# A change to a kernel

A Trainium2 kernel in raw Bass. Each change is traced through the code before it is run; then its result is given, and at the end why.

## The kernel

This version passes the check below. Parts that the changes do not touch are left out, as marked.

~~~python
from contextlib import ExitStack
import concourse.bass as bass
from concourse import mybir
F32 = mybir.dt.float32
BF16 = mybir.dt.bfloat16
ALU = mybir.AluOpType
ACT = mybir.ActivationFunctionType
X_AXIS = mybir.AxisListType.X
P = 128
BATCH, SEQ, D = 2, 2048, 128
TOK = BATCH * SEQ
TILES = TOK // P
CHUNK = 512
CHUNKS = TOK // CHUNK
TPC = CHUNK // P
HEADS = 16
DK = D // HEADS
PAIRS = HEADS // 2
FEAT = 64
EXPERTS = 8
LN_EPS = 1e-5
EPS = 1e-6
PARTS = 3
# ... lines 24 to 29 stand in the diff
    pass
class Step:
    def __init__(self, turn, per_turn, number):
        self.turn, self.per_turn, self.number = turn, per_turn, number
    def __add__(self, n):
        return Step(self.turn, self.per_turn, self.number + n)
    def at(self, each, more):
        constant = self.number * each + more
        return constant if self.turn is None else self.turn * (self.per_turn * each) + constant
def bc(ap, shape):
# ... lines 40 to 46 stand in the diff
                for semaphore in taken:
                    pool.sem_clear(semaphore)
# ... lines 49 to 55 stand in the diff
    with ExitStack() as ctx:
        cleared = stage_semaphores(k, ctx, "consts_")("cleared")
        block = ctx.enter_context(nc.Block())
        @block.gpsimd
        def _(pool):
            pool.memset(k.ident[:, :], 0.0).then_inc(cleared, 1)
# ... lines 62 to 74 stand in the diff
            n += 2
            for part in range(PARTS):
                pool.affine_select(out=k.expert_rows[:, :, :], in_=k.expert_rows[:, :, :],
                                   compare_op=ALU.not_equal, fill=1.0, base=-EXPERTS * part,
                                   pattern=[[-1, EXPERTS], [0, P]], channel_multiplier=1).then_inc(cleared, 1)
                n += 1
                pool.wait_ge(cleared, n)
            for group in range(4):
                head = group % 2
                cols = k.sum_parity[:, 9 * head:9 * head + 9]
                pool.affine_select(out=cols, in_=cols, compare_op=ALU.not_equal, fill=1.0, base=-32 * group,
                                   pattern=[[-1, 9]], channel_multiplier=1).then_inc(cleared, 1)
                n += 1
                pool.wait_ge(cleared, n)
            pool.memset(k.pair_mask[0:FEAT, 0:DK], 1.0).then_inc(cleared, 1)
            pool.wait_ge(cleared, n + 1)
            pool.memset(k.pair_mask[FEAT:P, DK:2 * DK], 1.0).then_inc(cleared, 1)
# ... lines 92 to 104 stand in the diff
        summed, centred, squared, varred, rooted, scaled, normed, turned, evacuated = (
            sem(n) for n in ("summed", "centred", "squared", "varred", "rooted", "scaled", "normed",
                             "turned", "evacuated"))
        block = ctx.enter_context(nc.Block())
        if x_dram is not None:
            x_tiles = x_dram.rearrange("b (t p) d -> p (b t) d", p=P)
            @block.sync
            def _(sp):
                for g in range(GROUPS):
                    sp.dma_start(x[:, g * GT:(g + 1) * GT, :], x_tiles[:, g * GT:(g + 1) * GT, :]).then_inc(x_in[g], 16)
                k.load_weights(sp)
        def tiles(g):
            return slice(g * GT, (g + 1) * GT)
        @block.vector
        def _(dve):
            def centre(g):
                if x_dram is not None:
                    dve.wait_ge(x_in[g], 16)
                nc.vector.tensor_reduce(total[:, tiles(g)], x[:, tiles(g), :], X_AXIS, ALU.add).then_inc(summed, 1)
                dve.wait_ge(summed, 2 * g + 1)
                nc.vector.tensor_scalar(mean[:, tiles(g)], total[:, tiles(g)], 1.0 / D, None, ALU.mult).then_inc(summed, 1)
                dve.wait_ge(summed, 2 * g + 2)
                nc.vector.tensor_tensor(xc[:, tiles(g), :], x[:, tiles(g), :],
                                        bc(mean[:, tiles(g)].unsqueeze(2), [P, GT, D]), ALU.subtract).then_inc(centred, 1)
            def variance(g):
                dve.wait_ge(squared, g + 1)
                nc.vector.tensor_reduce(total[:, tiles(g)], sq[:, tiles(g), :], X_AXIS, ALU.add).then_inc(varred, 1)
                dve.wait_ge(varred, 2 * g + 1)
                nc.vector.tensor_scalar(var[:, tiles(g)], total[:, tiles(g)], 1.0 / D, LN_EPS, ALU.mult, ALU.add).then_inc(varred, 1)
                dve.wait_ge(rooted, g + 1)
                nc.vector.reciprocal(rstd[:, tiles(g)], root[:, tiles(g)]).then_inc(scaled, 1)
# ... lines 136 to 141 left out
        def _(pool):
            for g in range(GROUPS):
                pool.wait_ge(scaled, g + 1)
                nc.gpsimd.tensor_tensor(sq[:, tiles(g), :], xc[:, tiles(g), :],
                                        bc(rstd[:, tiles(g)].unsqueeze(2), [P, GT, D]), ALU.mult).then_inc(normed, 1)
        @block.scalar
        def _(act):
            def square(g):
                act.wait_ge(centred, g + 1)
                nc.scalar.activation(sq[:, tiles(g), :], xc[:, tiles(g), :], ACT.Square).then_inc(squared, 1)
            square(0)
            for g in range(GROUPS):
                if g + 1 < GROUPS:
                    square(g + 1)
                act.wait_ge(varred, 2 * g + 2)
                nc.scalar.activation(root[:, tiles(g)], var[:, tiles(g)], ACT.Sqrt).then_inc(rooted, 1)
            for c in range(CHUNKS):
                act.wait_ge(turned, c + 1)
                nc.scalar.activation(xnT[:, c * CHUNK:(c + 1) * CHUNK], bank[:, c % 8, :], ACT.Copy).then_inc(evacuated, 1)
        @block.tensor
        def _(pe):
            for c in range(CHUNKS):
                pe.wait_ge(normed, c // 2 + 1)
                for t in range(TPC):
                    mm = nc.tensor.transpose(bank[:, c % 8, t * P:(t + 1) * P], sq[:, c * TPC + t, :], k.ident[:, :])
                mm.then_inc(turned, 1)
def linear_attention(k, w, sT):
    nc = k.nc
    xnT, bank = k.xnT, k.bank
    FR = 8
    with ExitStack() as ctx:
        sem = stage_semaphores(k, ctx, "la_")
        sb = lambda name, shape: ctx.enter_context(nc.sbuf_tensor(f"la_{name}", shape, F32))
# ... lines 175 to 185 left out
            sem(n) for n in ("cleared", "q_ready", "k_ready", "v_ready", "q_out", "k_out", "v_out", "feat_ready",
                             "feat_out", "feat_used", "kv_out", "kvT_ready", "weights_out",
                             "den_step", "out_ready", "s_ready", "s_out"))
        block = ctx.enter_context(nc.Block())
        CB = CHUNKS // BATCH
        NF = 2 * TPC * CB
        Q_BANK, K_BANK, V_BANK, F_BANK, KV_BANK, T_BANK = 0, 1, 2, 3, 5, 7
        NUM_BANK, DEN_BANK, S_BANK = (0, 2), (1, 7), 5
# ... lines 194 to 196 left out
        def _(pool):
            pool.memset(v[:, :, :, :], 0.0).then_inc(cleared, 1)
            pool.wait_ge(cleared, 1)
            pool.memset(v[:, :, :, 2 * DK:2 * DK + 1], 1.0).then_inc(cleared, 1)
            pool.memset(num_w[:, :, :], 0.0).then_inc(cleared, 1)
            pool.memset(den_w[:, :, :], 0.0).then_inc(cleared, 1)
# ... lines 203 to 285 left out
        def _(act):
            k.wait_weights(act)
            for b in range(BATCH):
                for c in range(CB):
                    n = CB * b + c
                    act.wait_ge(q_ready, n + 1)
                    nc.scalar.activation(qT[:, n * CHUNK:(n + 1) * CHUNK], bank[:, Q_BANK, :], ACT.Identity,
                                         bias=w.bq[:, :]).then_inc(q_out, 1)
                    act.wait_ge(k_ready, n + 1)
                    nc.scalar.activation(kT[:, n * CHUNK:(n + 1) * CHUNK], bank[:, K_BANK, :], ACT.Identity,
                                         bias=w.bk[:, :]).then_inc(k_out, 1)
                act.wait_ge(feat_used, 2 * NF * b + NF)
                nc.scalar.activation(kvT[:, :, :], bank[:, KV_BANK:KV_BANK + 2, 0:P], ACT.Copy).then_inc(kv_out, 1)
                for c in range(CB):
                    n = CB * b + c
                    act.wait_ge(s_ready, n + 1)
                    nc.scalar.activation(sT[:, n * CHUNK:(n + 1) * CHUNK], bank[:, S_BANK + n % 2, :], ACT.Identity,
                                         bias=w.bo[:, :]).then_inc(s_out, 1)
        @block.vector
        def _(dve):
# ... lines 306 to 324 left out
            for b in range(BATCH):
# ... lines 326 to 335 left out
                turned = bank[:, T_BANK, 0:2 * P].rearrange("p (j e) -> p j e", e=32)
# ... lines 337 to 345 left out
def gates(k, tag, Wg, gT, gTf, bg=None, top=2):
    nc = k.nc
    bank, xnT = k.bank, k.xnT
    with ExitStack() as ctx:
        sem = stage_semaphores(k, ctx, f"{tag}_")
        sb = lambda name, shape, dt=F32: ctx.enter_context(nc.sbuf_tensor(f"{tag}_{name}", shape, dt))
        p = sb("probs", [P, TILES, EXPERTS])
        left = sb("left", [P, TILES, EXPERTS])
        hot = sb("hot", [P, TILES, EXPERTS])
        mask = sb("mask", [P, TILES, EXPERTS])
        one = sb("one", [P, TILES])
        col = sb("col", [P, EXPERTS])
        parts = sb("parts", [P, TILES, PARTS * EXPERTS], BF16)
        scored, stepped, exped, exp_ready, sum_ready, sum_done, gates_ready, turned, taken = (
            sem(n) for n in ("scored", "stepped", "exped", "exp_ready", "sum_ready", "sum_done", "gates_ready",
                             "turned", "taken"))
        block = ctx.enter_context(nc.Block())
        wide = [P, TILES, EXPERTS]
        LOGIT, SUM, TURN = 0, 1, 2
        per = 1024 // P
        @block.tensor
        def _(pe):
            k.wait_late(pe)
            for t in range(TILES):
                mm = nc.tensor.matmul(bank[:, LOGIT, t * EXPERTS:(t + 1) * EXPERTS], xnT[:, t * P:(t + 1) * P], Wg[:, :],
                                      start=True, stop=True)
            mm.then_inc(scored, 1)
            if top == 1:
                pe.wait_ge(sum_ready, 1)
                nc.tensor.matmul(bank[:, SUM, 0:EXPERTS], k.ones[:, :], col[:, :], start=True, stop=True).then_inc(sum_done, 1)
            pe.wait_ge(gates_ready, 1)
            for t in range(TILES):
                out = bank[:, TURN + t // per, :].bitcast(BF16)[0:PARTS * EXPERTS, (t % per) * P:(t % per + 1) * P]
                mm = nc.tensor.transpose(out, parts[:, t, :], k.identb[:, :])
                if t % per == per - 1:
                    mm.then_inc(turned, 1)
        @block.scalar
        def _(act):
            act.wait_ge(exp_ready, 1)
            nc.scalar.activation(p[:, :, :], left[:, :, :], ACT.Exp).then_inc(exped, 1)
            for n in range(TILES // per):
                act.wait_ge(turned, n + 1)
                src = bank[:, TURN + n, :].bitcast(BF16)[0:PARTS * EXPERTS, :]
                nc.scalar.activation(gT[:, n * per * P:(n + 1) * per * P], src, ACT.Copy).then_inc(taken, 1)
                if gTf is not None:
                    nc.scalar.activation(gTf[:, n * per * P:(n + 1) * per * P], src, ACT.Copy).then_inc(taken, 1)
        @block.vector
        def _(dve):
            n = 0
            def step(ins):
                nonlocal n
                ins.then_inc(stepped, 1)
                n += 1
                dve.wait_ge(stepped, n)
            tt, ts, red = nc.vector.tensor_tensor, nc.vector.tensor_scalar, nc.vector.tensor_reduce
            spread = lambda a: bc(a.unsqueeze(2), wide)
            k.wait_late(dve)
            dve.wait_ge(scored, 1)
# ... lines 404 to 408 left out
            tt(left[:, :, :], logits, spread(one[:, :]), ALU.subtract).then_inc(exp_ready, 1)
            dve.wait_ge(exped, 1)
# ... lines 411 to 427 left out
            if top == 1:
                red(col[:, :], p[:, :, :].rearrange("p t e -> p e t"), X_AXIS, ALU.add).then_inc(sum_ready, 1)
                dve.wait_ge(sum_done, 1)
                step(ts(col[:, :], bank[:, SUM, 0:EXPERTS], EPS, None, ALU.add))
                step(nc.vector.reciprocal(col[:, :], col[:, :]))
                step(tt(p[:, :, :], p[:, :, :], bc(col[:, :].unsqueeze(1), wide), ALU.mult))
                step(ts(p[:, :, :], p[:, :, :], float(TOK), None, ALU.mult))
            part = lambda i: parts[:, :, i * EXPERTS:(i + 1) * EXPERTS]
            step(nc.vector.tensor_copy(part(0), p[:, :, :]))
# ... lines 437 to 442 stand in the diff
    HB = hidden // P
    K = EXPERTS * HB
    R = 4
    with ExitStack() as ctx:
        sem = stage_semaphores(k, ctx, f"{tag}_")
        sb = lambda name, shape, dt=F32: ctx.enter_context(nc.sbuf_tensor(f"{tag}_{name}", shape, dt))
        gs = sb("gate", [P, 2, CHUNK])
        hs = sb("hidden", [P, R, CHUNK])
        hg = sb("gated", [P, R, CHUNK])
        g_ready, g_out, h_ready, h_out, hg_out, hg_used, y_out = (
            sem(n) for n in ("g_ready", "g_out", "h_ready", "h_out", "hg_out", "hg_used", "y_out"))
        block = ctx.enter_context(nc.Block())
        G_BANK, H_BANK, Y_BANK = (1, 2), (3, 4, 5, 7), 6
# ... lines 456 to 458 left out
        def _(pe):
            k.wait_late(pe)
            with pe.Fori(0, CHUNKS, 1) as i:
                x_in = xnT[:, bass.ds(i * CHUNK, CHUNK)]
                def second(n):
                    if n == 0:
                        pe.wait_ge(y_out, i + Y_FREE)
# ... lines 466 to 469 left out
                    mm = nc.tensor.matmul(bank[:, Y_BANK, :], W2[:, n, :], hg[:, n % R, :],
                                          start=(n == 0 and b2 is None), stop=(n == K - 1))
                    mm.then_inc(hg_used, 1)
                for n in range(K):
                    e, hb = n // HB, n % HB
                    if hb == 0:
                        pe.wait_ge(g_out, i * EXPERTS + (e - 1 + G_FREE))
                    pe.wait_ge(h_out, i * K + (n - R + 1 + H_FREE))
                    nc.tensor.matmul(bank[:, H_BANK[n % R], :], W1[:, n * P:(n + 1) * P], x_in,
                                     start=True, stop=True).then_inc(h_ready, 1)
# ... lines 480 to 487 left out
        def _(act):
            k.wait_late(act)
            act.sem_inc(g_out, G_FREE)
            act.sem_inc(h_out, H_FREE)
            act.sem_inc(y_out, Y_FREE)
            with act.Fori(0, CHUNKS, 1) as i:
                for n in range(K):
# ... lines 495 to 501 left out
                    if b1 is None:
                        ins = nc.scalar.activation(hs[:, n % R, :], bank[:, H_BANK[n % R], :], ACT.Relu)
                    else:
                        ins = nc.scalar.activation(hs[:, n % R, :], bank[:, H_BANK[n % R], :], ACT.Relu, bias=b1[:, n:n + 1])
# ... lines 506 to 509 left out
        def _(dve):
            dve.sem_inc(hg_out, HG_FREE)
            with dve.Fori(0, CHUNKS, 1) as i:
                for n in range(K):
                    e = n // HB
                    dve.wait_ge(g_out, i * EXPERTS + (e + 1 + G_FREE))
                    dve.wait_ge(h_out, i * K + (n + 1 + H_FREE))
                    dve.wait_ge(hg_used, i * K + (n - R + 1 + USED_FREE))
                    nc.vector.tensor_tensor(hg[:, n % R, :], hs[:, n % R, :], gs[:, e % 2, :], ALU.mult).then_inc(hg_out, 1)
        @block.gpsimd
        def _(pool):
            pool.sem_inc(hg_used, USED_FREE)
def add_gated(k, sT, gT):
    nc = k.nc
    bank = k.bank
    with ExitStack() as ctx:
        sem = stage_semaphores(k, ctx, "add_")
        product, turned, added = sem("product"), sem("turned"), sem("added")
        block = ctx.enter_context(nc.Block())
        @block.vector
        def _(dve):
            for c in range(CHUNKS + 1):
                if c < CHUNKS:
                    at = slice(c * CHUNK, (c + 1) * CHUNK)
                    nc.vector.tensor_tensor(sT[:, at], sT[:, at], gT[:, at], ALU.mult).then_inc(product, 1)
                if c:
                    dve.wait_ge(turned, c)
                    x = k.x[:, (c - 1) * TPC:c * TPC, :].rearrange("p t d -> p (t d)")
                    nc.vector.tensor_tensor(x, x, bank[:, (c - 1) % 8, :], ALU.add).then_inc(added, 1)
        @block.tensor
        def _(pe):
            for c in range(CHUNKS):
                pe.wait_ge(product, c + 1)
                for t in range(TPC):
                    at = (c * TPC + t) * P
                    mm = nc.tensor.transpose(bank[:, c % 8, t * P:(t + 1) * P], sT[:, at:at + P], k.ident[:, :])
                mm.then_inc(turned, 1)
# ... lines 547 to 551 left out
    bank, xnT = k.bank, k.xnT
    NG = SEQ // CHUNK
    with ExitStack() as ctx:
        sem = stage_semaphores(k, ctx, f"op{b}_")
        sb = lambda name, shape, dt=F32: ctx.enter_context(nc.sbuf_tensor(f"op{b}_{name}", shape, dt))
# ... lines 557 to 560 left out
        total, root, rstd = (st[:, i] for i in range(3))
# ... lines 562 to 564 left out
            sem(n) for n in ("cleared", "projected", "squared", "stat", "rooted", "scaled", "weighted", "roped",
                             "cast1", "left1", "cast2", "split_ready", "v_out", "turned", "taken_a", "taken_d"))
        block = ctx.enter_context(nc.Block())
        proj = bank[:, 0:TPC, :]
        qk_psum = [proj[:, :, i * D:(i + 1) * D].rearrange("p t (h e) -> p t h e", e=DK) for i in range(2)]
        flat = lambda t, i: t[:, i].rearrange("p t h e -> p (t h) e")
# ... lines 571 to 703 left out
def softmax_attention(k, b, QT, KT, V, attn):
    nc = k.nc
    bank = k.bank
# ... lines 707 to 710 left out
    R = 3
    PR = 8
    S_BANK, M_BANK, O_BANK, T_BANK = 0, 3, 6, 7
    AHEAD = 20
    SHIFTS_AFTER = 6
    with ExitStack() as ctx:
        sem = stage_semaphores(k, ctx, f"at{b}_")
        sb = lambda name, shape, dt=F32: ctx.enter_context(nc.sbuf_tensor(f"at{b}_{name}", shape, dt))
# ... lines 719 to 721 left out
        probs = sb("probs", [P, PR, CHUNK])
        tops = sb("tops", [P, 2, 2 * TPC, QC])
        neg = sb("neg", [P, 2 * TPC])
        left = sb("left", [P, 2, 2 * TPC])
# ... lines 726 to 730 left out
            sem(n) for n in ("cleared", "copy_allowed", "q_loaded", "k_loaded", "v_loaded", "m_ready", "m_out", "neg_ready",
                             "shift_step", "shift_ready", "shiftT_ready", "shift_in", "s_ready", "p_ready", "p_used",
                             "sums_out", "turned", "inv_ready", "attn_out", "pair_done"))
        block = ctx.enter_context(nc.Block())
# ... lines 735 to 737 left out
        ahead.turn = None
# ... lines 739 to 767 left out
            def load(pair, par):
                before_copy()
                chosen = lambda t, rows: t[rows, bass.ds(pair.at(1, 0), 1), :].rearrange("p a t -> p (a t)")
                nc.gpsimd.tensor_copy(queries[par][:, :], chosen(QT, slice(0, P))).then_inc(q_loaded, 1)
                pool.wait_ge(q_loaded, pair.at(1, 1))
                for h in range(2):
                    rows = slice(h * HEAD_ROWS, (h + 1) * HEAD_ROWS)
                    before_copy()
                    nc.gpsimd.tensor_copy(keys[par][h][rows, :], chosen(KT, rows)).then_inc(k_loaded, 1)
                    pool.wait_ge(k_loaded, pair.at(2, h + 1))
                before_copy()
                for h in range(2):
                    src = V[:, :, bass.ds(pair.at(2 * DK, h * DK), DK)]
                    nc.gpsimd.tensor_copy(values[par][:, :, h, 0:DK], src).then_inc(v_loaded, 1)
# ... lines 782 to 814 left out
        def _(pe):
# ... lines 816 to 858 left out
            def pair_steps(pair, chunk, par, final):
                for c in range(QC):
# ... lines 861 to 893 left out
                    for t in range(TPC):
                        mm = nc.tensor.matmul(bank[:, T_BANK, 256 + 18 * t:256 + 18 * (t + 1)], sumsT[:, t * P:(t + 1) * P],
# ... lines 896 to 903 left out
        def _(act):
            def take_shifts(m, par, c):
                act.wait_ge(shiftT_ready, m.at(1, 1))
                for h in range(2):
                    rows = slice(h * HEAD_ROWS + SHIFT, h * HEAD_ROWS + SHIFT + PARTS)
                    nc.scalar.activation(queries[par][rows, c * CHUNK:(c + 1) * CHUNK],
                                         bank[rows, T_BANK, 0:CHUNK // 2].bitcast(BF16), ACT.Copy).then_inc(shift_in, 1)
            def exponential(n, s):
# ... lines 912 to 914 left out
                nc.scalar.activation(probs[:, s % PR, :], bank[:, S_BANK + s % R, :], ACT.Exp).then_inc(p_ready, 1)
# ... lines 916 to 918 left out
            def pair_steps(pair, chunk, par, final):
                for c in range(QC):
# ... lines 921 to 929 left out
                    nc.scalar.activation(sumsT[:, :], bank[:, O_BANK, :], ACT.Copy).then_inc(sums_out, 1)
            turns(act, pair_steps)
        @block.vector
        def _(dve):
            TAKEN = AHEAD + G
            def maxima(m, of):
# ... lines 936 to 939 left out
                if of[-1] == S - 1:
# ... lines 941 to 943 left out
                    nc.vector.tensor_reduce(neg[:, :], tops[:, m.number % 2], X_AXIS, ALU.max, negate=True).then_inc(neg_ready, 1)
            maxima(Step(None, 0, 0), range(S))
            maxima(Step(None, 0, 1), range(TAKEN))
            def pair_steps(pair, chunk, par, final):
                for c in range(QC):
                    n = chunk + c
                    if not (final and c == QC - 1):
                        maxima(n + 1, range(TAKEN, S))
                    if not (final and c >= QC - 2):
                        maxima(two_on(n), range(TAKEN))
                    dve.wait_ge(turned, n.at(1, 1))
                    sums = bank[:, T_BANK, 256:256 + 18 * TPC].rearrange("p (t h e) -> p t h e", h=2, e=DK + 1)
                    nc.vector.reciprocal(inv[:, :].rearrange("p (t h) -> p t h", h=2), sums[:, :, :, DK]).then_inc(inv_ready, 1)
                    dve.wait_ge(inv_ready, n.at(1, 1))
                    to = attn[:, c * TPC:(c + 1) * TPC, bass.ds(pair.at(2 * DK, 0), 2 * DK)]
                    nc.vector.tensor_tensor(to.rearrange("p t (h e) -> p t h e", h=2), sums[:, :, :, 0:DK],
# ... lines 960 to 966 stand in the diff
    with ExitStack() as ctx:
        sem = stage_semaphores(k, ctx, f"fin{b}_")
# ... lines 969 to 1012 stand in the diff
                sp.wait_ge(added, c + 1)
                t0 = (b * NG + c) * TPC
                sp.dma_start(out_tiles[:, t0:t0 + TPC, :], k.x[:, t0:t0 + TPC, :]).then_inc(stored, 16)
            sp.wait_ge(stored, 16 * NG)
def build(nc, a, out):
    with ExitStack() as whole:
        def sb(ctx, name, shape, dt=F32):
            return ctx.enter_context(nc.sbuf_tensor(name, shape, dt))
        k, w = Core(), Core()
        k.nc = nc
        k.whole = whole
        k.bank = whole.enter_context(nc.psum_tensor("bank", [P, 8, CHUNK], F32))
        k.x = sb(whole, "x", [P, TILES, D])
        k.xnT = sb(whole, "xnT", [P, TOK])
        k.ident = sb(whole, "ident", [P, P])
        k.identb = sb(whole, "identb", [P, P], BF16)
        k.ones = sb(whole, "ones", [P, P])
        k.expert_rows = sb(whole, "expert_rows", [PARTS * EXPERTS, EXPERTS, P], BF16)
        k.sum_parity = sb(whole, "sum_parity", [P, 18])
        k.pair_mask = sb(whole, "pair_mask", [P, 2 * DK])
        k.weight_rank = sb(whole, "weight_rank", [P, EXPERTS])
        w.wqkv = sb(whole, "wqkv", [P, 3 * D])
        w.woT = sb(whole, "woT", [P, D])
        w.norm_w = sb(whole, "norm_w", [P, 2, DK])
        w.cos = sb(whole, "cos", [P, TPC, DK // 2])
        w.sin = sb(whole, "sin", [P, TPC, DK // 2])
        w.Wg1 = sb(whole, "Wg1", [P, EXPERTS])
# ... lines 1040 to 1046 stand in the diff
        W11 = sb(second, "W11", [P, EXPERTS * hidden1])
        W21 = sb(second, "W21", [P, n1, D])
        first = ExitStack()
        w.Wq, w.Wk, w.Wv = (sb(first, n, [P, D]) for n in ("Wq", "Wk", "Wv"))
        w.Wo = sb(first, "Wo", [P, 2, D])
        w.rw = sb(first, "rw", [P, HEADS * FEAT])
        w.bq, w.bk, w.bo = (sb(first, n, [P, 1]) for n in ("bq", "bk", "bo"))
        w.bv = sb(first, "bv", [P, D])
        Wg0 = sb(first, "Wg0", [P, EXPERTS])
        W10 = sb(first, "W10", [P, EXPERTS * hidden0])
        W20 = sb(first, "W20", [P, n0, D])
        b10 = sb(first, "b10", [P, n0])
        b20 = sb(first, "b20", [PARTS * EXPERTS, D])
        sT = sb(first, "sT", [P, TOK])
        column = lambda v: v.rearrange("(p o) -> p o", o=1)
        spread = lambda v: v.rearrange("(o n) -> o n", o=1).partition_broadcast(P)
# ... lines 1063 to 1068 left out
        late_loads = [(Wg0[:, :], a["L0_ffn_Wg"]),
                      (W10[:, :].rearrange("p (e h) -> p e h", e=EXPERTS), a["L0_ffn_W1"].rearrange("e d h -> d e h")),
                      (W20[:, :, :], a["L0_ffn_W2"].rearrange("e (b p) d -> p (e b) d", p=P)),
                      (b10[:, :], a["L0_ffn_b1T"])]
        late_loads += [(b20[EXPERTS * i:EXPERTS * (i + 1), :], a["L0_ffn_b2"]) for i in range(PARTS)]
        late_loads += [(w.Wg1[:, :], a["L1_ffn_Wg"]), (w.bg1[:, :], spread(a["L1_ffn_bg"])),
                       (w.wqkv[:, 0:D], a["L1_attn_wqT"]), (w.wqkv[:, D:2 * D], a["L1_attn_wkT"]),
                       (w.wqkv[:, 2 * D:3 * D], a["L1_attn_wvT"]), (w.woT[:, :], a["L1_attn_woT"]),
                       (w.norm_w[:, 0, :], spread(a["L1_attn_q_norm_w"])), (w.norm_w[:, 1, :], spread(a["L1_attn_k_norm_w"])),
# ... lines 1078 to 1089 stand in the diff
        k.wait_weights = lambda eng: eng.wait_ge(early, 16 * len(early_loads))
        k.wait_late = lambda eng: eng.wait_ge(late, 16 * len(late_loads))
        k.clear = [(w.rw[:, :], 0.0), (w.Wo[:, :, :], 0.0), (w.cos[:, :, :], 1.0), (w.sin[:, :, :], 0.0)]
        constants(k)
        normalise(k, "ln0", a["L0_attn_x"])
        linear_attention(k, w, sT)
        with ExitStack() as ctx:
# ... lines 1097 to 1110 stand in the diff
                QT = sb(ctx, f"QT{b}", [P, PAIRS, SEQ], BF16)
                KT = sb(ctx, f"KT{b}", [P, PAIRS, SEQ], BF16)
                V = sb(ctx, f"V{b}", [P, SEQ // P, D])
# ... lines 1114 to 1120 stand in the diff
    import concourse.bacc as _bacc
    from concourse import mybir as _mybir
    from concourse.bass_utils import run_bass_kernel_spmd as _run
    nc = _bacc.Bacc("TRN2", target_bir_lowering=False, num_devices=1)
    arrays, args = {}, {}
    for name, a in inputs.items():
        a = _np.asarray(a)
        if name in _TURNED:
            name, a = _TURNED[name], a.T
# ... lines 1130 to 1134 left out
    out = nc.dram_tensor("out_dram", (BATCH, SEQ, D), F32, kind="ExternalOutput").ap()
# ... lines 1136 to 1138 left out
~~~

## The check

Each version is built for the chip and then run in the instruction-level simulator with its race detector on. The run must end, and the outputs must be finite and agree with the reference within bounds. A version can fail by a data race, a semaphore race, a deadlock, NaN or inf, wrong values, a read of memory that it has not written, or a refusal by the build. The simulator fills memory that was never written with NaN and refuses most reads of bytes that still belong to an earlier tile.

## Change 1, to the kernel above

~~~diff
--- before.py
+++ after.py
@@ -24,6 +24,8 @@
 GROUPS = 4
 GT = TILES // GROUPS
 ROPE = 508
+SLOT_TILES = TILES + EXPERTS - 1
+SLOTS = SLOT_TILES * P
 HEAD_ROWS = 64
 SHIFT = 32
 class Core:
@@ -40,7 +42,9 @@
     return ap.to_broadcast(shape)
 def stage_semaphores(k, ctx, stage):
     nc, taken = k.nc, []
-    def clear():
+    def clear(failed, *_):
+        if failed:
+            return
         with nc.Block() as block:
             @block.gpsimd
             def _(pool):
@@ -49,7 +53,7 @@
     def sem(name):
         taken.append(ctx.enter_context(nc.semaphore(stage + name)))
         return taken[-1]
-    ctx.callback(clear)
+    ctx.push(clear)
     return sem
 def constants(k):
     nc = k.nc
@@ -62,13 +66,19 @@
             pool.memset(k.identb[:, :], 0.0).then_inc(cleared, 1)
             pool.memset(k.expert_rows[:, :, :], 0.0).then_inc(cleared, 1)
             pool.memset(k.ones[:, :], 1.0)
+            pool.memset(k.before[:, :], 1.0).then_inc(cleared, 1)
+            pool.memset(k.zeros[:, :], 0.0).then_inc(k.zeros_ready, 1)
+            pool.iota(k.number[:, :], [[1, SLOT_TILES]], base=0, channel_multiplier=0, allow_small_or_imprecise_dtypes=True)
+            pool.iota(k.tile_start[:, :], [[P, TILES]], base=0, channel_multiplier=0, allow_small_or_imprecise_dtypes=True)
             for ap, value in k.clear:
                 pool.memset(ap, value)
             pool.memset(k.sum_parity[:, :], 0.0).then_inc(cleared, 1)
             pool.memset(k.pair_mask[:, :], 0.0).then_inc(cleared, 1)
             pool.memset(k.weight_rank[:, :], 0.0).then_inc(cleared, 1)
-            n = 6
+            n = 7
             pool.wait_ge(cleared, n)
+            pool.affine_select(out=k.before[:, :], in_=k.before[:, :], compare_op=ALU.is_ge, fill=0.0, base=-1,
+                               pattern=[[1, P]], channel_multiplier=-1)
             for m in (k.ident, k.identb):
                 pool.affine_select(out=m[:, :], in_=m[:, :], compare_op=ALU.not_equal, fill=1.0, base=0,
                                    pattern=[[-1, P]], channel_multiplier=1).then_inc(cleared, 1)
@@ -92,13 +102,13 @@
             pool.wait_ge(cleared, n + 2)
             for e in range(EXPERTS):
                 pool.memset(k.weight_rank[:, e:e + 1], float(EXPERTS - e))
-def normalise(k, tag, x_dram=None):
+def normalise(k, tag, x_dram=None, rows=None):
     nc = k.nc
     x, xnT, bank = k.x, k.xnT, k.bank
     with ExitStack() as ctx:
         sem = stage_semaphores(k, ctx, f"{tag}_")
         xc = ctx.enter_context(nc.sbuf_tensor(f"{tag}_centred", [P, TILES, D], F32))
-        sq = ctx.enter_context(nc.sbuf_tensor(f"{tag}_squares", [P, TILES, D], F32))
+        sq = rows if rows is not None else ctx.enter_context(nc.sbuf_tensor(f"{tag}_squares", [P, TILES, D], F32))
         st = ctx.enter_context(nc.sbuf_tensor(f"{tag}_stats", [P, 5, TILES], F32))
         total, mean, var, root, rstd = (st[:, i, :] for i in range(5))
         x_in = [sem(f"x_in{g}") for g in range(GROUPS)]
@@ -437,6 +447,226 @@
             step(tt(left[:, :, :], p[:, :, :], part(0), ALU.subtract))
             step(nc.vector.tensor_copy(part(1), left[:, :, :]))
             tt(part(2), left[:, :, :], part(1), ALU.subtract).then_inc(gates_ready, 1)
+def route(k, tag, Wg, bg, rows, r, sorted_dram):
+    nc = k.nc
+    bank, xnT = k.bank, k.xnT
+    with ExitStack() as ctx:
+        sem = stage_semaphores(k, ctx, f"{tag}_")
+        sb = lambda name, shape, dt=F32: ctx.enter_context(nc.sbuf_tensor(f"{tag}_{name}", shape, dt))
+        p = sb("probs", [P, TILES, EXPERTS])
+        left = sb("left", [P, TILES, EXPERTS])
+        hot = sb("hot", [P, TILES, EXPERTS])
+        counts = [sb(f"counts{i}", [P, TILES, EXPERTS]) for i in range(2)]
+        over = sb("over", [P, EXPERTS, TILES])
+        upto = sb("upto", [P, EXPERTS, EXPERTS])
+        tiles = sb("tiles", [P, 3, EXPERTS])
+        past = sb("past", [P, SLOT_TILES, EXPERTS])
+        at = sb("at", [P, SLOT_TILES])
+        one = sb("one", [P, TILES])
+        col = sb("col", [P, EXPERTS])
+        scored, stepped, exped, exp_ready, sum_ready, sum_done, hot_ready, counted, slot_ready, scattered = (
+            sem(n) for n in ("scored", "stepped", "exped", "exp_ready", "sum_ready", "sum_done", "hot_ready",
+                             "counted", "slot_ready", "scattered"))
+        block = ctx.enter_context(nc.Block())
+        wide = [P, TILES, EXPERTS]
+        LOGIT, SUM, WITHIN, TOTAL = 0, 1, 2, 3
+        NW = TILES * EXPERTS
+        @block.tensor
+        def _(pe):
+            for t in range(TILES):
+                mm = nc.tensor.matmul(bank[:, LOGIT, t * EXPERTS:(t + 1) * EXPERTS], xnT[:, t * P:(t + 1) * P], Wg[:, :],
+                                      start=True, stop=True)
+            mm.then_inc(scored, 1)
+            pe.wait_ge(hot_ready, 1)
+            flat = hot[:, :, :].rearrange("p t e -> p (t e)")
+            nc.tensor.matmul(bank[:, WITHIN, 0:NW], k.before[:, :], flat, start=True, stop=True)
+            nc.tensor.matmul(bank[:, TOTAL, 0:NW], k.ones[:, :], flat, start=True, stop=True).then_inc(counted, 1)
+            pe.wait_ge(sum_ready, 1)
+            nc.tensor.matmul(bank[:, SUM, 0:EXPERTS], k.ones[:, :], col[:, :], start=True, stop=True).then_inc(sum_done, 1)
+        @block.scalar
+        def _(act):
+            act.wait_ge(exp_ready, 1)
+            nc.scalar.activation(p[:, :, :], left[:, :, :], ACT.Exp).then_inc(exped, 1)
+        @block.gpsimd
+        def _(pool):
+            pool.wait_ge(k.zeros_stored, 16 * 8)
+            pool.wait_ge(slot_ready, 1)
+            for t in range(TILES):
+                pool.indirect_dma_start(sorted_dram, bass.IndirectOffsetOnAxis(ap=r.slot[:, t:t + 1], axis=0),
+                                        rows[:, t, :], None).then_inc(scattered, 16)
+            pool.wait_ge(scattered, 16 * TILES)
+        @block.vector
+        def _(dve):
+            n = 0
+            def step(ins):
+                nonlocal n
+                ins.then_inc(stepped, 1)
+                n += 1
+                dve.wait_ge(stepped, n)
+            tt, ts, red, cp = nc.vector.tensor_tensor, nc.vector.tensor_scalar, nc.vector.tensor_reduce, nc.vector.tensor_copy
+            spread = lambda a: bc(a.unsqueeze(2), wide)
+            in_bank = lambda i: bank[:, i, 0:NW].rearrange("p (t e) -> p t e", e=EXPERTS)
+            number = k.number[:, 0:EXPERTS]
+            tt(upto[:, :, :], bc(number.unsqueeze(2), [P, EXPERTS, EXPERTS]), bc(number.unsqueeze(1), [P, EXPERTS, EXPERTS]), ALU.is_ge)
+            dve.wait_ge(scored, 1)
+            step(tt(p[:, :, :], in_bank(LOGIT), bc(bg[:, :].unsqueeze(1), wide), ALU.add))
+            step(red(one[:, :], p[:, :, :], X_AXIS, ALU.max))
+            tt(left[:, :, :], p[:, :, :], spread(one[:, :]), ALU.subtract).then_inc(exp_ready, 1)
+            dve.wait_ge(exped, 1)
+            step(red(one[:, :], p[:, :, :], X_AXIS, ALU.add))
+            step(nc.vector.reciprocal(one[:, :], one[:, :]))
+            step(tt(p[:, :, :], p[:, :, :], spread(one[:, :]), ALU.mult))
+            step(red(one[:, :], p[:, :, :], X_AXIS, ALU.max))
+            step(tt(hot[:, :, :], p[:, :, :], spread(one[:, :]), ALU.is_equal))
+            step(tt(hot[:, :, :], hot[:, :, :], bc(k.weight_rank[:, :].unsqueeze(1), wide), ALU.mult))
+            step(red(one[:, :], hot[:, :, :], X_AXIS, ALU.max))
+            tt(hot[:, :, :], hot[:, :, :], spread(one[:, :]), ALU.is_equal).then_inc(hot_ready, 1)
+            dve.wait_ge(counted, 1)
+            step(cp(counts[0][:, :, :], in_bank(TOTAL)))
+            i, d = 0, 1
+            while d < TILES:
+                cp(counts[1 - i][:, 0:d, :], counts[i][:, 0:d, :])
+                step(tt(counts[1 - i][:, d:TILES, :], counts[i][:, d:TILES, :], counts[i][:, 0:TILES - d, :], ALU.add))
+                i, d = 1 - i, 2 * d
+            total = counts[i][:, TILES - 1, :]
+            mine, end, start = (tiles[:, j, :] for j in range(3))
+            step(tt(over[:, :, :], bc(total.unsqueeze(2), [P, EXPERTS, TILES]), bc(k.tile_start[:, :].unsqueeze(1), [P, EXPERTS, TILES]), ALU.is_gt))
+            step(red(mine, over[:, :, :], X_AXIS, ALU.add))
+            step(tt(upto[:, :, :], upto[:, :, :], bc(mine.unsqueeze(1), [P, EXPERTS, EXPERTS]), ALU.mult))
+            step(red(end, upto[:, :, :], X_AXIS, ALU.add))
+            step(tt(start, end, mine, ALU.subtract))
+            step(ts(start, start, float(P), None, ALU.mult))
+            step(tt(left[:, :, :], counts[i][:, :, :], bc(start.unsqueeze(1), wide), ALU.add))
+            step(tt(left[:, :, :], left[:, :, :], in_bank(TOTAL), ALU.subtract))
+            step(tt(left[:, :, :], left[:, :, :], in_bank(WITHIN), ALU.add))
+            step(tt(left[:, :, :], left[:, :, :], hot[:, :, :], ALU.mult))
+            step(red(one[:, :], left[:, :, :], X_AXIS, ALU.add))
+            cp(r.slot[:, :], one[:, :]).then_inc(slot_ready, 1)
+            step(tt(past[:, :, :], bc(k.number[:, :].unsqueeze(2), [P, SLOT_TILES, EXPERTS]), bc(end.unsqueeze(1), [P, SLOT_TILES, EXPERTS]), ALU.is_ge))
+            step(red(at[:, :], past[:, :, :], X_AXIS, ALU.add))
+            step(ts(at[:, :], at[:, :], float(EXPERTS - 1), float(r.hidden), ALU.min, ALU.mult))
+            cp(r.weight_at[:, :], at[:, :])
+            step(tt(p[:, :, :], p[:, :, :], hot[:, :, :], ALU.mult))
+            red(col[:, :], p[:, :, :].rearrange("p t e -> p e t"), X_AXIS, ALU.add).then_inc(sum_ready, 1)
+            dve.wait_ge(sum_done, 1)
+            step(ts(col[:, :], bank[:, SUM, 0:EXPERTS], EPS, None, ALU.add))
+            step(nc.vector.reciprocal(col[:, :], col[:, :]))
+            step(tt(p[:, :, :], p[:, :, :], bc(col[:, :].unsqueeze(1), wide), ALU.mult))
+            step(ts(p[:, :, :], p[:, :, :], float(TOK), None, ALU.mult))
+            red(r.gate[:, :], p[:, :, :], X_AXIS, ALU.add)
+def sorted_experts(k, tag, W1, W2, r, rows, sorted_dram, made_dram):
+    nc = k.nc
+    bank = k.bank
+    HB = r.hidden // P
+    GROUP_OF = 13
+    NG = SLOT_TILES // GROUP_OF
+    assert NG * GROUP_OF == SLOT_TILES
+    with ExitStack() as ctx:
+        sem = stage_semaphores(k, ctx, f"{tag}_")
+        sb = lambda name, shape, dt=F32: ctx.enter_context(nc.sbuf_tensor(f"{tag}_{name}", shape, dt))
+        slots = sb("slots", [P, SLOT_TILES, D])
+        slotsT = sb("slotsT", [P, SLOTS])
+        xT = sb("xT", [P, P])
+        h = sb("h", [P, r.hidden])
+        hT = sb("hT", [P, r.hidden])
+        x_in = [sem(f"x_in{g}") for g in range(NG)]
+        (x_turned, xT_out, x_ready, h_ready, h_out, h_turned, hT_out, y_ready, y_out, y_stored, gathered,
+         scaled) = (sem(n) for n in ("x_turned", "xT_out", "x_ready", "h_ready", "h_out", "h_turned", "hT_out", "y_ready",
+                                     "y_out", "y_stored", "gathered", "scaled"))
+        x_allowed = sem("x_allowed")
+        block = ctx.enter_context(nc.Block())
+        H_BANK, HT_BANK, Y_BANK = 0, 1, 2
+        NT = -(-SLOT_TILES // TPC)
+        T_BANKS = 4
+        dram_tiles = lambda d, g: d[g * GROUP_OF * P:(g + 1) * GROUP_OF * P, :].rearrange("(j p) d -> p j d", p=P)
+        group = lambda g: slots[:, g * GROUP_OF:(g + 1) * GROUP_OF, :]
+        in_bank = lambda n: min(TPC, SLOT_TILES - n * TPC)
+        @block.sync
+        def _(sp):
+            for g in range(NG):
+                sp.dma_start(group(g), dram_tiles(sorted_dram, g)).then_inc(x_in[g], 16)
+            for g in range(NG):
+                sp.wait_ge(y_out, (g + 1) * GROUP_OF)
+                sp.dma_start(dram_tiles(made_dram, g), group(g)).then_inc(y_stored, 16)
+        @block.tensor
+        def _(pe):
+            for n in range(NT):
+                if n >= T_BANKS:
+                    pe.wait_ge(xT_out, n - T_BANKS + 1)
+                pe.wait_ge(x_in[min(n * TPC + in_bank(n) - 1, SLOT_TILES - 1) // GROUP_OF], 16)
+                for i in range(in_bank(n)):
+                    mm = nc.tensor.transpose(bank[:, 3 + n % T_BANKS, i * P:(i + 1) * P], slots[:, n * TPC + i, :], k.ident[:, :])
+                mm.then_inc(x_turned, 1)
+            def hidden(j, at):
+                pe.wait_ge(x_ready, j + 1)
+                nc.tensor.matmul(bank[:, H_BANK, 0:r.hidden], xT[:, :], W1[:, bass.ds(at, r.hidden)], start=True, stop=True).then_inc(h_ready, 1)
+            def turn(j):
+                pe.wait_ge(h_out, j + 1)
+                for i in range(HB):
+                    mm = nc.tensor.transpose(bank[:, HT_BANK, i * P:(i + 1) * P], h[:, i * P:(i + 1) * P], k.ident[:, :])
+                mm.then_inc(h_turned, 1)
+            def made(j, at):
+                pe.wait_ge(hT_out, j + 1)
+                for i in range(HB):
+                    mm = nc.tensor.matmul(bank[:, Y_BANK, 0:D], hT[:, i * P:(i + 1) * P], W2[:, bass.ds(at + i * P, D)],
+                                          start=(i == 0), stop=(i == HB - 1))
+                mm.then_inc(y_ready, 1)
+            load = lambda j: pe.value_load(r.weight_at[0:1, j], min_val=0, max_val=(EXPERTS - 1) * r.hidden)
+            hidden(0, load(slice(0, 1)))
+            turn(0)
+            with pe.Fori(0, SLOT_TILES - 1, 1) as i:
+                now, before = load(bass.ds(i + 1, 1)), load(bass.ds(i, 1))
+                hidden(i + 1, now)
+                pe.wait_ge(y_out, i)
+                made(i, before)
+                turn(i + 1)
+            pe.wait_ge(y_out, SLOT_TILES - 1)
+            made(SLOT_TILES - 1, load(slice(SLOT_TILES - 1, SLOT_TILES)))
+        @block.gpsimd
+        def _(pool):
+            pool.wait_ge(xT_out, NT)
+            nc.gpsimd.tensor_copy(xT[:, :], slotsT[:, 0:P]).then_inc(x_ready, 1)
+            with pool.Fori(0, SLOT_TILES - 1, 1) as i:
+                pool.wait_ge(h_ready, i + 1)
+                pool.sem_inc(x_allowed, 1)
+                nc.gpsimd.tensor_copy(xT[:, :], slotsT[:, bass.ds(i * P + P, P)]).then_inc(x_ready, 1)
+            pool.wait_ge(y_stored, 16 * NG)
+            for t in range(TILES):
+                pool.indirect_dma_start(rows[:, t, :], None, made_dram,
+                                        bass.IndirectOffsetOnAxis(ap=r.slot[:, t:t + 1], axis=0)).then_inc(gathered, 16)
+        @block.scalar
+        def _(act):
+            for n in range(0, NT, 2):
+                act.wait_ge(x_turned, n + 1)
+                nc.scalar.activation(slotsT[:, n * CHUNK:n * CHUNK + in_bank(n) * P], bank[:, 3 + n % T_BANKS, 0:in_bank(n) * P],
+                                     ACT.Copy).then_inc(xT_out, 1)
+                if n + 1 < NT:
+                    act.wait_ge(x_turned, n + 2)
+                    nc.scalar.activation(slotsT[:, (n + 1) * CHUNK:(n + 1) * CHUNK + in_bank(n + 1) * P],
+                                         bank[:, 3 + (n + 1) % T_BANKS, 0:in_bank(n + 1) * P], ACT.Copy).then_inc(xT_out, 1)
+            def relu(j):
+                act.wait_ge(h_ready, j + 1)
+                nc.scalar.activation(h[:, :], bank[:, H_BANK, 0:r.hidden], ACT.Relu).then_inc(h_out, 1)
+            def keep(j, to):
+                act.wait_ge(y_ready, j + 1)
+                nc.scalar.activation(to.rearrange("p a d -> p (a d)"), bank[:, Y_BANK, 0:D], ACT.Copy).then_inc(y_out, 1)
+            relu(0)
+            with act.Fori(0, SLOT_TILES - 1, 1) as i:
+                relu(i + 1)
+                keep(i, slots[:, bass.ds(i, 1), :])
+            keep(SLOT_TILES - 1, slots[:, SLOT_TILES - 1:SLOT_TILES, :])
+            for g in range(GROUPS):
+                act.wait_ge(scaled, g + 1)
+                nc.scalar.activation(rows[:, g * GT:(g + 1) * GT, :], rows[:, g * GT:(g + 1) * GT, :], ACT.Silu)
+        @block.vector
+        def _(dve):
+            with dve.Fori(0, SLOT_TILES, 1) as i:
+                dve.wait_ge(h_turned, i + 1)
+                nc.vector.tensor_copy(hT[:, :], bank[:, HT_BANK, 0:r.hidden]).then_inc(hT_out, 1)
+            for g in range(GROUPS):
+                dve.wait_ge(gathered, 16 * GT * (g + 1))
+                part = rows[:, g * GT:(g + 1) * GT, :]
+                nc.vector.tensor_tensor(part, part, bc(r.gate[:, g * GT:(g + 1) * GT].unsqueeze(2), [P, GT, D]), ALU.mult).then_inc(scaled, 1)
 def experts(k, tag, W1, W2, gT, hidden, out, b1=None, b2=None, gTf=None):
     nc = k.nc
     bank, xnT = k.bank, k.xnT
@@ -960,7 +1190,7 @@
                                             bc(inv[:, :].rearrange("p (t h) -> p t h", h=2).unsqueeze(3), [P, TPC, 2, DK]),
                                             ALU.mult).then_inc(attn_out, 1)
             turns(dve, pair_steps)
-def finish(k, b, w, attn, gT, out_dram):
+def finish(k, b, w, attn, g_rows, out_dram):
     nc = k.nc
     bank = k.bank
     NG = SEQ // CHUNK
@@ -969,44 +1199,38 @@
         sb = lambda name, shape: ctx.enter_context(nc.sbuf_tensor(f"fin{b}_{name}", shape, F32))
         attnT = sb("attnT", [P, NG, CHUNK])
         product = sb("product", [P, NG, CHUNK])
-        turned, taken, projected, gated, back, added, stored = (
-            sem(n) for n in ("turned", "taken", "projected", "gated", "back", "added", "stored"))
+        turned, taken, projected, gated, added, stored = (
+            sem(n) for n in ("turned", "taken", "projected", "gated", "added", "stored"))
         block = ctx.enter_context(nc.Block())
         out_tiles = out_dram.rearrange("b (t p) d -> p (b t) d", p=P)
         @block.tensor
         def _(pe):
-            for c in range(NG + 2):
+            for c in range(NG + 1):
                 if c < NG:
                     for t in range(TPC):
-                        mm = nc.tensor.transpose(bank[:, c % 2, t * P:(t + 1) * P], attn[:, c * TPC + t, :], k.ident[:, :])
-                        if c >= 2 and t == 0:
-                            pass
+                        mm = nc.tensor.transpose(bank[:, c, t * P:(t + 1) * P], attn[:, c * TPC + t, :], k.ident[:, :])
                     mm.then_inc(turned, 1)
-                if 0 <= c - 1 < NG:
+                if c:
                     pe.wait_ge(taken, c)
-                    nc.tensor.matmul(bank[:, 2 + (c - 1) % 2, :], w.woT[:, :], attnT[:, c - 1, :], start=True, stop=True).then_inc(projected, 1)
-                if c >= 2:
-                    pe.wait_ge(gated, c - 1)
                     for t in range(TPC):
-                        mm = nc.tensor.transpose(bank[:, 4 + (c - 2), t * P:(t + 1) * P], product[:, c - 2, t * P:(t + 1) * P], k.ident[:, :])
-                    mm.then_inc(back, 1)
+                        mm = nc.tensor.matmul(bank[:, NG + c - 1, t * P:(t + 1) * P], attnT[:, c - 1, t * P:(t + 1) * P], w.woT[:, :],
+                                              start=True, stop=True)
+                    mm.then_inc(projected, 1)
         @block.scalar
         def _(act):
             for c in range(NG):
                 act.wait_ge(turned, c + 1)
-                nc.scalar.activation(attnT[:, c, :], bank[:, c % 2, :], ACT.Copy).then_inc(taken, 1)
+                nc.scalar.activation(attnT[:, c, :], bank[:, c, :], ACT.Copy).then_inc(taken, 1)
         @block.vector
         def _(dve):
-            for c in range(NG + 1):
-                if c < NG:
-                    dve.wait_ge(projected, c + 1)
-                    at = SEQ * b + c * CHUNK
-                    nc.vector.tensor_tensor(product[:, c, :], bank[:, 2 + c % 2, :], gT[:, at:at + CHUNK], ALU.mult).then_inc(gated, 1)
-                if c:
-                    dve.wait_ge(back, c)
-                    t0 = (b * NG + c - 1) * TPC
-                    x = k.x[:, t0:t0 + TPC, :].rearrange("p t d -> p (t d)")
-                    nc.vector.tensor_tensor(x, x, bank[:, 4 + (c - 1), :], ALU.add).then_inc(added, 1)
+            def flat(a, c):
+                t0 = (b * NG + c) * TPC
+                return a[:, t0:t0 + TPC, :].rearrange("p t d -> p (t d)")
+            for c in range(NG):
+                dve.wait_ge(projected, c + 1)
+                nc.vector.tensor_tensor(product[:, c, :], bank[:, NG + c, :], flat(g_rows, c), ALU.mult).then_inc(gated, 1)
+                dve.wait_ge(gated, c + 1)
+                nc.vector.tensor_tensor(flat(k.x, c), flat(k.x, c), product[:, c, :], ALU.add).then_inc(added, 1)
         @block.sync
         def _(sp):
             for c in range(NG):
@@ -1040,7 +1264,21 @@
         w.bg1 = sb(whole, "bg1", [P, EXPERTS])
         early = whole.enter_context(nc.semaphore("early_weights_in"))
         late = whole.enter_context(nc.semaphore("late_weights_in"))
-        g1T = sb(whole, "g1T", [P, TOK])
+        g_rows = sb(whole, "g_rows", [P, TILES, D])
+        g0T = g_rows[:, :, :].rearrange("p t d -> p (t d)")
+        k.before = sb(whole, "before", [P, P])
+        k.zeros = sb(whole, "zeros", [P, SLOTS * D // P // 8])
+        k.number = sb(whole, "number", [P, SLOT_TILES])
+        k.tile_start = sb(whole, "tile_start", [P, TILES])
+        k.zeros_ready = whole.enter_context(nc.semaphore("zeros_ready"))
+        k.zeros_stored = whole.enter_context(nc.semaphore("zeros_stored"))
+        sorted_dram = nc.dram_tensor("sorted_tokens", (SLOTS, D), F32).ap()
+        made_dram = nc.dram_tensor("made_of_sorted", (SLOTS, D), F32).ap()
+        r = Core()
+        r.hidden = a["L1_ffn_W1"].shape[2]
+        r.gate = sb(whole, "gate1", [P, TILES])
+        r.slot = sb(whole, "slot", [P, TILES], mybir.dt.uint32)
+        r.weight_at = sb(whole, "weight_at", [P, SLOT_TILES], mybir.dt.int32)
         hidden0, hidden1 = a["L0_ffn_W1"].shape[2], a["L1_ffn_W1"].shape[2]
         n0, n1 = EXPERTS * hidden0 // P, EXPERTS * hidden1 // P
         second = ExitStack()
@@ -1078,12 +1316,16 @@
                        (W11[:, :].rearrange("p (e h) -> p e h", e=EXPERTS), a["L1_ffn_W1"].rearrange("e d h -> d e h")),
                        (W21[:, :, :], a["L1_ffn_W2"].rearrange("e (b p) d -> p (e b) d", p=P))]
         lead = TPC * P - ROPE
-        for r, name in ((w.cos, "L1_attn_rope_cos"), (w.sin, "L1_attn_rope_sin")):
-            late_loads += [(r[lead:P, 0, :], a[name][0:P - lead, :]),
-                           (r[:, 1:TPC, :], a[name][P - lead:ROPE, :].rearrange("(t p) f -> p t f", p=P))]
+        for table, name in ((w.cos, "L1_attn_rope_cos"), (w.sin, "L1_attn_rope_sin")):
+            late_loads += [(table[lead:P, 0, :], a[name][0:P - lead, :]),
+                           (table[:, 1:TPC, :], a[name][P - lead:ROPE, :].rearrange("(t p) f -> p t f", p=P))]
         def load_weights(sp):
             for to, of in early_loads:
                 sp.dma_start(to, of).then_inc(early, 16)
+            sp.wait_ge(k.zeros_ready, 1)
+            zero_rows = sorted_dram.rearrange("a d -> (a d)").rearrange("(i p f) -> i p f", i=8, p=P)
+            for i in range(8):
+                sp.dma_start(zero_rows[i], k.zeros[:, :]).then_inc(k.zeros_stored, 16)
             for to, of in late_loads:
                 sp.dma_start(to, of).then_inc(late, 16)
         k.load_weights = load_weights
@@ -1097,14 +1339,12 @@
             gT = sb(ctx, "g0_parts", [PARTS * EXPERTS, TOK], BF16)
             gTf = sb(ctx, "g0_parts32", [PARTS * EXPERTS, TOK])
             gates(k, "gate0", Wg0, gT, gTf, top=2)
-            experts(k, "ffn0", W10, W20, gT, hidden0, g1T, b10, b20, gTf)
-        add_gated(k, sT, g1T)
+            experts(k, "ffn0", W10, W20, gT, hidden0, g0T, b10, b20, gTf)
+        add_gated(k, sT, g0T)
         first.close()
-        normalise(k, "ln1")
-        with ExitStack() as ctx:
-            gT = sb(ctx, "g1_parts", [PARTS * EXPERTS, TOK], BF16)
-            gates(k, "gate1", w.Wg1, gT, None, w.bg1, top=1)
-            experts(k, "ffn1", W11, W21, gT, hidden1, g1T)
+        normalise(k, "ln1", rows=g_rows)
+        route(k, "route", w.Wg1, w.bg1, g_rows, r, sorted_dram)
+        sorted_experts(k, "ffn1", W11, W21[:, :, :].rearrange("p n d -> p (n d)"), r, g_rows, sorted_dram, made_dram)
         second.close()
         for b in range(BATCH):
             with ExitStack() as ctx:
@@ -1114,7 +1354,7 @@
                 attn = sb(ctx, f"attn{b}", [P, SEQ // P, D])
                 attention_operands(k, b, w, QT, KT, V)
                 softmax_attention(k, b, QT, KT, V, attn)
-                finish(k, b, w, attn, g1T, out)
+                finish(k, b, w, attn, g_rows, out)
 _TURNED = {"L1_attn_wq": "L1_attn_wqT", "L1_attn_wk": "L1_attn_wkT", "L1_attn_wv": "L1_attn_wvT", "L1_attn_wo": "L1_attn_woT"}
 def kernel(**inputs):
     import numpy as _np
~~~

### Trace

1. Hunks in order:
   - `SLOT_TILES` = 32+8-1 = 39 and `SLOTS` = 4992 are added.
   - The semaphore clear moves from `ctx.callback` to `ctx.push`, with a `failed` argument.
   - `constants` gains `before`, `zeros`, `number`, `tile_start`, and `n = 7`.
   - `normalise` may use `rows` as `sq`.
   - `route` is new: banks 0 to 3, a scatter into `sorted_dram`, semaphores including `scattered`.
   - `sorted_experts` is new: banks 0 to 6, dynamic loops, a gather with `gathered`.
   - `finish` uses banks 0-3 and 4-7 and loses `back`.
   - `build` adds buffers, two DRAM tensors and zero stores, renames a loop variable, and replaces the layer 1 calls.

2. `ctx.push(clear)` is called where `ctx.callback` was, so its place in the exit order is unchanged. On a normal exit `failed` is None and the clear is emitted; it returns None, so exceptions still pass through. The rename `for table, name` keeps `r` as the Core. Both close.

3. Constants: the increments before the wait come from ident (its line is left out, but the old count includes it), identb, expert_rows, before, sum_parity, pair_mask and weight_rank. The old constant was 6, and one was added, giving 7. The select on `before` keeps 1 where j - p - 1 >= 0, so before[p,j] = 1 for p < j. It has no increment, but its first reader is in a much later block. `zeros` signals `zeros_ready`, and sp waits for it before the stores. Zero rows: 8·128·624 = 638976 = 4992·128 elements, and `zeros` has 4992·128/128/8 = 624 columns. The shapes agree.

4. Does the scatter race with the zero stores? Pool has `pool.wait_ge(k.zeros_stored, 16 * 8)`, the full sum of all eight stores, and then waits on `slot_ready`. A full-sum wait can pass only when every store has landed. The scatter ends with `pool.wait_ge(scattered, 16 * TILES)`, again the full sum of 512. Closed.

5. Route arithmetic: `counts` is scanned with d = 1, 2, 4, 8, 16, giving inclusive tile totals. `over` counts t with total > 128t, which is the ceiling of total/128. `upto[e,f]` is e >= f, so `end` is inclusive and `start` = (end-mine)·128. Slot = start + inclusive - tile total + earlier tokens within the tile; lhsT = `before` gives exactly the sum over p < j. At most 32+7 = 39 tiles are used, so slots stay below 4992. Spare tiles yield 8, cut to 7, times hidden. Every value is an exact small integer, and `slot` and `weight_at` are filled before the block ends.

6. Route ordering: `left` goes to ACT through `exp_ready` and returns through `exped`. `hot` goes to PE through `hot_ready`, and banks 2 and 3 are read after `counted`. The TOTAL matmul carries the increment, and PE matmuls complete in program order, as the Trainium skill's TensorE page states, so WITHIN is done too. SUM is written in bank 1 while DVE may read nothing there until `sum_done`. `Wg1` and `bg1` are late loads; PE and DVE both waited for `late` in `gates` earlier. No bank is shared at once.

7. `sorted_experts` input: NT = 10, and the last bank holds 3 tiles. At n = 0, 1, 2 the last tile is 3, 7, 11, group 0. At n = 3 it is 15, group 1, and tile 12 of group 0 was already covered by the n = 0 wait. At n = 9 it is 38, group 2. Bank 3+n%4 is reused at n = 4 after `xT_out` >= 1. Each input group has its own `x_in[g]`.

8. Main loop. PE in trip i: hidden(i+1), wait `y_out` >= i, made(i), turn(i+1).
   - xT: pool waits `h_ready` >= i+1 before overwriting it.
   - H bank: turn(i) already waited `h_out` >= i+1.
   - h: relu(i+1) waits `h_ready` >= i+2, which lies after the turn(i) transposes in PE order.
   - HT bank: made(i) waits `hT_out` >= i+1 before turn(i+1).
   - hT: DVE's next copy waits `h_turned` >= i+2, after made(i).
   - Y bank: `y_out` >= i means keep(i-1) is done.
   - Trip 0 asks `y_out` >= 0, trip 20 asks 20, and the tail asks 38.
   - ACT runs relu(i+1) and then keep(i), matching PE's order, so no cycle forms.
   - `x_allowed` is only incremented, and nothing waits on it.

9. Weight offsets: expert e lies at e·hidden in W11 and, after the flattening, at (e·hidden/128)·128 = e·hidden in W21; `made` adds i·P. These match `weight_at`.

10. Output stores: sp waits 13, 26, 39 on `y_out`. Pool then waits `y_stored` >= 48, the sum of the three, before the gather. Ordered.

11. Gather: pool issues 32 indirect DMAs in a row, each `.then_inc(gathered, 16)`, with no wait between them. DVE does `dve.wait_ge(gathered, 16 * GT * (g + 1))` with GT = 8, so it waits for 128, 256, 384, 512. Can 128 be met by anything other than DMAs 0 to 7? The Trainium skill's DMA page says each of 16 engines posts its own +1 when its share lands, and that two DMAs in flight sharing one semaphore can pass a wait before the earlier one has landed. Here DMA 8 is in flight at g = 0: if engine 3 lags with its share of DMA 7 while engine 0 has posted for DMA 8, the sum is 127+1 = 128. DVE would then multiply `rows[:, 0:8, :]` with part of tile 7 not gathered. Nothing else stands between them: pool waits on nothing after issuing, and one queue does not order completion. Only g = 3, at 512, is a full sum. The other partial waits on input DMAs (`x_in[g]` here and in `normalise`) use one semaphore per group, which this one does not. This remains open.

12. `finish`: banks c = 0-3 for the transposes and 4-7 for the projections are each written once. out[tok, d] = attnT tile transposed times woT, the row layout of `g_rows`. DVE waits `gated` before adding, and sp waits `added`. Dropping `back` removes only its own transposes. Space: small persistent buffers grow by about 4 KiB and g1T's 16 KiB becomes g_rows; the full sum cannot be formed, as sizes are left out.

13. Weighing: values, loop hand-offs, banks and the zeroing all close. What stays is the wait on `gathered` for 128, 256 and 384, which increments from DMAs 8 and later can meet. The structure is present on every schedule, although the stale data needs a lagging engine. The semaphore itself would be reported first, ahead of the data race on `rows` that follows from it. Forecast: a semaphore race on `gathered`.

Verdict before the run: it fails with a semaphore race (chance of passing: 20 in 100).

### Result

The version failed with a semaphore race.

~~~text
SemaphoreRace: DVE (I-3546) waits for semaphore $190 ffn1_gathered >= 128, which can be met by Pool (I-3383) (incremented it to 16), Pool (I-3386) (incremented it to 32), Pool (I-3389) (incremented it to 48), Pool (I-3392) (incremented it to 64), Pool (I-3395) (incremented it to 80), Pool (I-3398) (incremented it to 96), Pool (I-3401) (incremented it to 112), Pool (I-3404) (incremented it to 128) and also by Pool (I-3425) (incremented it to 240), Pool (I-3428) (incremented it to 256), Pool (I-3431) (incremented it to 272), Pool (I-3434) (incremented it to 288), Pool (I-3437) (incremented it to 304), Pool (I-3440) (incremented it to 320), Pool (I-3443) (incremented it to 336), Pool (I-3446) (incremented it to 352): on hardware the wait may pass after either.
~~~

## Trying a fix

Step 11 found this fault: the message's DVE wait on `ffn1_gathered` >= 128 counts Pool I-3383 to I-3404, yet I-3425 to I-3446 (240 to 352) can also meet it. The repair tried here gives each group of `GT` gathers its own count.

~~~diff
--- before.py
+++ after.py
@@ -571,7 +571,8 @@
         hT = sb("hT", [P, r.hidden])
         x_in = [sem(f"x_in{g}") for g in range(NG)]
-        (x_turned, xT_out, x_ready, h_ready, h_out, h_turned, hT_out, y_ready, y_out, y_stored, gathered,
+        gathered = [sem(f"gathered{g}") for g in range(GROUPS)]
+        (x_turned, xT_out, x_ready, h_ready, h_out, h_turned, hT_out, y_ready, y_out, y_stored,
          scaled) = (sem(n) for n in ("x_turned", "xT_out", "x_ready", "h_ready", "h_out", "h_turned", "hT_out", "y_ready",
-                                     "y_out", "y_stored", "gathered", "scaled"))
+                                     "y_out", "y_stored", "scaled"))
         x_allowed = sem("x_allowed")
         block = ctx.enter_context(nc.Block())
@@ -634,5 +635,5 @@
             for t in range(TILES):
                 pool.indirect_dma_start(rows[:, t, :], None, made_dram,
-                                        bass.IndirectOffsetOnAxis(ap=r.slot[:, t:t + 1], axis=0)).then_inc(gathered, 16)
+                                        bass.IndirectOffsetOnAxis(ap=r.slot[:, t:t + 1], axis=0)).then_inc(gathered[t // GT], 16)
         @block.scalar
         def _(act):
@@ -665,5 +666,5 @@
                 nc.vector.tensor_copy(hT[:, :], bank[:, HT_BANK, 0:r.hidden]).then_inc(hT_out, 1)
             for g in range(GROUPS):
-                dve.wait_ge(gathered, 16 * GT * (g + 1))
+                dve.wait_ge(gathered[g], 16 * GT)
                 part = rows[:, g * GT:(g + 1) * GT, :]
                 nc.vector.tensor_tensor(part, part, bc(r.gate[:, g * GT:(g + 1) * GT].unsqueeze(2), [P, GT, D]), ALU.mult).then_inc(scaled, 1)
~~~

Gathers 8g to 8g+7 are now the only increments of `gathered[g]`, and together they make 128, so each wait is a full sum and no later gather can meet it. The stage takes three more semaphores out of the 256 on the core, of which some are reserved; the old one was number 190, so they should fit. The waits on `scattered`, `zeros_stored`, `y_stored` and `stored` are already full sums. A fault in `finish` that the first stop hid remains possible, but its hand-offs close on reading. Chance of passing: 84 in 100.

The patched version passed the check.

By the patched lines each group's wait counts only its own eight gathers, and the pass shows that this check finds no second fault in `finish` behind the first; the patched version was not run on a chip. The patch cures the fault. It keeps the 32 gathers in a row and the group-wise overlap with DVE, and gives up only three more semaphores. The other printed waits on shared DMA semaphores ask for full sums, so no other printed wait needs this repair. A count of its own for each group is one repair, not the only one: had Pool waited for each group's full count before it issued the next group, the later increments would have come after the counted ones, and one semaphore would have been enough.

## Why change 1 failed

The deciding rule, which the Trainium skill's DMA page gives and the message bears out, is that a partial wait cannot tell apart DMAs in flight that share a semaphore, because each engine posts its own +1. Before the change layer 1 ran `gates` and `experts`, whose printed lines issue no gather. A chip could be harmed too: DVE could multiply rows whose gather has not fully landed.

The trace in hindsight. The forecast of the trace was right, and step 11 decided it. Its example, gather 8 with 127+1 = 128, is not among the increments that the message lists; those are later ones on the same semaphore, which is the same fault. Step 3's numbers recount: 4992·128/128/8 = 624, and 8·128·624 = 638976 = 4992·128. One remark in step 3 is false: it says that the line of ident is left out, but `pool.memset(k.ident[:, :], 0.0).then_inc(cleared, 1)` is printed in the kernel; the count of 7 stands. The patched version's pass settles the doubts over the zero stores, slot arithmetic, bank hand-offs and loop for this check. Step 12 left the space sum unformed; the build accepted the patched version.

To carry over. When several DMAs in flight increment one semaphore, check for each wait that every increment it does not count is ordered after the wait or after the increments that it counts. Where that does not hold, give each group its own semaphore, put a wait between the groups, or wait for the full sum.
